# A change to a kernel

A Trainium2 kernel in raw Bass. Each change is traced through the code before it is run; then its result is given, and at the end why.

## The inputs

From the reference program:

~~~python
kernel_name = 'mk_seq_preln_d2_jaxref_r4_515e0a'
~~~

The reference program's inputs, by name, type and shape:

~~~text
L0_attn_x: float32 [4, 1024, 256]
L0_attn_W_in: float32 [256, 1024]
L0_attn_W_A: float32 [512, 16]
L0_attn_W_B: float32 [512, 16]
L0_attn_W_C: float32 [512, 16]
L0_attn_W_out: float32 [512, 256]
L0_attn_norm_w: float32 [512]
L0_ffn_gate_w: float32 [8, 256]
L0_ffn_gate_b: float32 [8]
L0_ffn_w1: float32 [8, 256, 512]
L0_ffn_b1: float32 [8, 512]
L0_ffn_w2: float32 [8, 512, 256]
L0_ffn_b2: float32 [8, 256]
L1_attn_W_qkv: float32 [768, 256]
L1_attn_W_o: float32 [256, 256]
L1_ffn_Wr: float32 [256, 16]
L1_ffn_Wg: float32 [16, 256, 128]
L1_ffn_Wu: float32 [16, 256, 128]
L1_ffn_Wd: float32 [16, 128, 256]
L1_ffn_Sg: float32 [256, 256]
L1_ffn_Su: float32 [256, 256]
L1_ffn_Sd: float32 [256, 256]
~~~

## The kernel

This version passes the check below. Parts that the changes do not touch are left out, as marked.

~~~python
import concourse.bass as bass
from concourse import mybir
from contextlib import ExitStack
FP32 = mybir.dt.float32
FP32R = mybir.dt.float32r
BF16 = mybir.dt.bfloat16
U32 = mybir.dt.uint32
ALU = mybir.AluOpType
ACT = mybir.ActivationFunctionType
AXX = mybir.AxisListType.X
P = 128
H = P // 2
BATCH, SEQ, DM = 4, 1024, 256
TOK = BATCH * SEQ
NT = TOK // P
TPB = SEQ // P
# ... lines 17 to 20 left out
NH, HD = 16, 16
RMS_EPS = 1.1920929e-07
class Chain:
    def __init__(self, eng, sem, per_tile):
        self.eng, self.sem, self.per, self.k, self.base = eng, sem, per_tile, 0, 0
    def at(self, t):
# ... lines 27 to 49 left out
def interleaved(eng, tiles, steps, unroll=2):
    lags = max(lag for lag, _ in steps)
    first = -(-(lags + 2) // unroll) * unroll
    def at(tau):
# ... lines 54 to 56 left out
    for tau in range(first):
        at(tau)
# ... lines 59 to 63 left out
    for tau in range(tiles, tiles + lags):
        at(tau)
# ... lines 66 to 74 left out
    c["one"] = one = sb("one", [P, 1])
# ... lines 76 to 109 left out
def ssm_project(nc, sb, pb, sem, c, x_in, xi_dram, abc_dram, w_in_dram, w_abc_dram, fetch):
# ... lines 111 to 137 left out
    with nc.Block() as block:
# ... lines 139 to 156 left out
        def _(dve):
            chain = Chain(dve, ln_steps, 2)
            def norm(t, k, s):
                dve.wait_ge(x_loaded[s], 16 * k + 16)
                chain.at(t)
# ... lines 162 to 241 left out
def ssm_scan(nc, sb, pb, sem, c, x_in, xi_dram, abc_dram, w_out_dram, norm_w_dram, x1_dram):
    ident, mhalf, one, neg_one, causal4 = c["ident"], c["mhalf"], c["one"], c["neg_one"], c["causal4"]
# ... lines 244 to 271 left out
    ps_s = pb("ps_s", [P, B4, P])
# ... lines 273 to 276 left out
    w_loaded, w_steps, zeroed = sem("b_w_loaded"), sem("b_w_steps"), sem("b_zeroed")
# ... lines 278 to 291 left out
    with nc.Block() as block:
# ... lines 293 to 310 left out
        def _(pool):
            nc.gpsimd.memset(ea[:], 0.0).then_inc(zeroed, 1)
            nc.gpsimd.memset(bx[:], 0.0).then_inc(zeroed, 1)
            nc.gpsimd.memset(diag["c0"][:], 0.0).then_inc(zeroed, 1)
            nc.gpsimd.memset(diag["c1"][:], 0.0).then_inc(zeroed, 1)
            nc.gpsimd.memset(diag["p"][:], 0.0).then_inc(zeroed, 1)
            nc.gpsimd.memset(bsm[:], 0.0).then_inc(zeroed, 1)
            nc.gpsimd.memset(scores[:], 0.0).then_inc(zeroed, 1)
            nc.gpsimd.memset(state[:], 0.0).then_inc(zeroed, 1)
# ... lines 320 to 326 left out
        def _(dve):
            dve.wait_ge(zeroed, 8)
# ... lines 329 to 347 left out
            def keep_scores(ch, k, s):
                wait_apart(dve, c["ready"], (s_done, ch + 1))
                nc.vector.copy_predicated(scores[0:H, s], causal4[0:H].bitcast(U32), ps_s[0:H]).then_inc(scores_ready, 1)
                nc.vector.copy_predicated(scores[H:P, s, :, H:P], causal4[H:P, :, H:P].bitcast(U32),
                                          ps_s[H:P, :, H:P]).then_inc(scores_ready, 1)
# ... lines 353 to 391 left out
        def _(act):
            act.wait_ge(zeroed, 2)
# ... lines 394 to 406 left out
            def copy_bxt(ch, k, s):
                act.wait_ge(bxt_done, ch + 1)
                wait(act, s_done, ch)
                nc.scalar.activation(bxt[:], ps_s[:, 0, :], ACT.Copy).then_inc(bxt_ready, 1)
# ... lines 411 to 426 left out
        def _(pe):
            pe.wait_ge(w_steps, KI)
            pe.wait_ge(zeroed, 8)
# ... lines 430 to 436 left out
            def transpose_bx(ch, k, s):
                pe.wait_ge(bx_ready, 5 * ch + 1)
                wait(pe, scores_ready, 2 * ch)
                nc.tensor.transpose(ps_s[:, 0, :], bx[:].rearrange("p b n -> p (b n)"), ident[:]).then_inc(bxt_done, 1)
# ... lines 441 to 451 left out
            def score(ch, k, s):
                pe.wait_ge(bxt_ready, ch + 1)
                nc.tensor.matmul(ps_s[0:H], bxt[:, 0:H], c0t[:], start=True, stop=True)
                pe.wait_ge(c1t_ready, ch + 1)
                nc.tensor.matmul(ps_s[H:P, :, H:P], bxt[:, H:P], c1t[:], start=True, stop=True).then_inc(s_done, 1)
# ... lines 457 to 490 left out
CAP = TOK + P
G = 2
NG = NT // G
def route(nc, sb, pb, sem, c, name, E, x_dram, xn_dram, gathered, w_gate_dram, gate_b_dram, kept, attn=None, fetch=None):
# ... lines 495 to 518 left out
    both = sb(name + "both", [P, 2, G, E], BF16)
# ... lines 520 to 526 left out
    before = sb(name + "before", [P, P], BF16)
# ... lines 528 to 557 left out
    w_loaded, set_up = sem(name + "w_loaded"), sem(name + "set_up")
# ... lines 559 to 571 left out
    with nc.Block() as block:
        @block.sync
        def _(sp):
# ... lines 575 to 609 left out
            sp.wait_ge(set_up, 9)
# ... lines 611 to 613 left out
            for e in range(E):
                at = sp.value_load(pad_row[0:1, e:e + 1], min_val=e * CAP, max_val=e * CAP + TOK)
                sp.dma_start(gathered[bass.ds(at, P), :], zeros[:]).then_inc(padded, 16)
            sp.wait_ge(padded, 32 * E)
        @block.gpsimd
        def _(pool):
            for tile, value in ((zeros, 0.0), (one_e, 1.0), (before, 1.0), (all_ones, 1.0)):
                nc.gpsimd.memset(tile[:], value).then_inc(set_up, 1)
            for tile, step, n in ((experts, 1, E), (free_row, CAP, E), (region, CAP, E), (index, 1, n_list)):
                nc.gpsimd.iota(tile[:], pattern=[[step, n]], base=0, channel_multiplier=0,
                               allow_small_or_imprecise_dtypes=True).then_inc(set_up, 1)
            pool.wait_ge(set_up, 8)
            nc.gpsimd.affine_select(out=before[:], in_=before[:], compare_op=ALU.is_gt, fill=0.0, base=0,
                                    pattern=[[1, P]], channel_multiplier=-1).then_inc(set_up, 1)
# ... lines 628 to 641 left out
        def _(dve):
# ... lines 643 to 650 left out
            def normalise(g, k, s):
# ... lines 652 to 658 left out
                norm_chain.at(g)
# ... lines 660 to 674 left out
            def choose(g, k, s):
                top_chain.at(g)
# ... lines 677 to 699 left out
            def place(g, k, s):
                place_chain.at(g)
# ... lines 702 to 712 left out
            dve.wait_ge(set_up, 9)
            pipeline(dve, NG, [nothing, scale, normalise, nothing, choose, place], order=(5, 4, 2, 1))
            chain = Chain(dve, list_steps, 19)
            chain.at(0)
# ... lines 717 to 747 left out
        def _(pe):
            pe.wait_ge(set_up, 9)
# ... lines 750 to 800 left out
def run_experts(nc, sb, pb, sem, c, name, E, gathered, outputs, kept, up, down, weights):
# ... lines 802 to 826 left out
    with nc.Block() as block:
# ... lines 828 to 835 left out
        def _(pe):
# ... lines 837 to 842 left out
            at = {}
            def look_up(t, k, s):
                at["up"] = entry(pe, t, 0, E - 1)
            def look_down(t, k, s):
                at["down"] = entry(pe, t, 0, E - 1)
            def go_up(t, k, s):
                e = at["up"]
# ... lines 850 to 860 left out
            def go_down(t, k, s):
                e = at["down"]
# ... lines 863 to 915 left out
def project_qkv(nc, sb, pb, sem, c, x_dram, outputs, kept, sum_dram, w_qkv_dram, rope_dram, qkt_dram, v_dram):
# ... lines 917 to 953 left out
    with nc.Block() as block:
# ... lines 955 to 1002 left out
        def _(dve):
            norm_chain = Chain(dve, ln_steps, 2)
            def norm(t, k, s):
# ... lines 1006 to 1014 left out
                norm_chain.at(t)
# ... lines 1016 to 1021 left out
                nc.vector.tensor_scalar(xn[:, s, :], x2[:, s, :], mean_var[:, s, 0:1], rstd[:, s:s + 1],
                                        ALU.subtract, ALU.mult).then_inc(xn_ready, 1)
            def turn(t, k, s):
                dve.wait_ge(qkv_done, t + 1)
                dve.wait_ge(rope_loaded[s], 16 * k + 16)
                wait(dve, qk_ready, t - 1)
                heads = ps_qkv[s][:, 0:QK].rearrange("p (h d) -> p h d", d=HD)
                pairs = ps_qkv[s][:, 0:QK].rearrange("p (h d two) -> p h d two", two=2, d=HD // 2)
                out = by_sin[:, s, :].rearrange("p (h d two) -> p h d two", two=2, d=HD // 2)
                sin = rope[:, s, 1, :].rearrange("p (d two) -> p d two", two=2)
                nc.vector.tensor_tensor(by_cos[:, s, :].rearrange("p (h d) -> p h d", d=HD), heads,
                                        rope[:, s, 0, :].unsqueeze(1).broadcast_to([P, 2 * NH, HD]), ALU.mult).then_inc(roped, 1)
                for i in range(2):
                    nc.vector.tensor_tensor(out[:, :, :, i], pairs[:, :, :, 1 - i],
                                            sin[:, :, i].unsqueeze(1).broadcast_to([P, 2 * NH, HD // 2]), ALU.mult).then_inc(roped, 1)
            def copy_lo(t, k, s):
                dve.wait_ge(lot_done, t + 1)
                wait(dve, qk_stored[s], 16 * k)
                nc.vector.tensor_copy(qkt[:, s, 4:8, :], ps_t[1][:]).then_inc(qkt_ready, 1)
            interleaved(dve, NT, [(2, norm), (5, turn), (7, copy_lo)])
        @block.scalar
        def _(act):
            def copy_xn(t, k, s):
                act.wait_ge(xnt_done, t + 1)
                wait(act, qkv_done, t - 1)
                nc.scalar.activation(xnt[:, s], ps_xnt[:], ACT.Copy).then_inc(xnt_ready, 1)
            def copy_v(t, k, s):
                act.wait_ge(qkv_done, t + 1)
                act.wait_ge(roped, 3 * t + 3)
                wait(act, v_stored[s], 16 * k)
                nc.scalar.activation(v_t[:, s, :], ps_qkv[s][:, QK:], ACT.Copy).then_inc(v_ready, 1)
            def round_qk(t, k, s):
                act.wait_ge(qk_ready, t + 1)
                wait(act, hit_done, t - 1)
                wait(act, lo_ready, t - 1)
                nc.scalar.activation(hi[:, s, :], qk[:, s, :], ACT.Copy).then_inc(hi_ready, 1)
            def copy_hi(t, k, s):
                act.wait_ge(hit_done, t + 1)
                wait(act, qk_stored[s], 16 * k)
                nc.scalar.activation(qkt[:, s, 0:4, :], ps_t[0][:], ACT.Copy).then_inc(qkt_ready, 1)
            interleaved(act, NT, [(3, copy_xn), (6, round_qk), (7, copy_hi), (5, copy_v)])
        @block.tensor
        def _(pe):
            pe.wait_ge(w_loaded, 16)
            def transpose_x(t, k, s):
                pe.wait_ge(xn_ready, t + 1)
                wait(pe, xnt_ready, t)
                for j in range(KD):
                    last = nc.tensor.transpose(ps_xnt[:, j, :], xn[:, s, j * P:(j + 1) * P], ident[:])
                last.then_inc(xnt_done, 1)
            def project(t, k, s):
                pe.wait_ge(xnt_ready, t + 1)
                wait(pe, roped, 3 * (t - 1))
                wait(pe, v_ready, t - 1)
                for n0, n1 in ((0, QK), (QK, 3 * DM)):
                    for j in range(KD):
                        last = nc.tensor.matmul(ps_qkv[s][:, n0:n1], xnt[:, s, j, :], w[:, j, n0:n1], start=(j == 0), stop=(j == KD - 1))
                last.then_inc(qkv_done, 1)
            def transpose_qk(t, k, s):
                pe.wait_ge(hi_ready, t + 1)
                wait(pe, qkt_ready, 2 * t)
                for j in range(4):
                    last = nc.tensor.transpose(ps_t[0][:, j, :], hi[:, s, j * P:(j + 1) * P].bitcast(FP32), ident[:])
                last.then_inc(hit_done, 1)
                pe.wait_ge(lo_ready, t + 1)
                for j in range(4):
                    last = nc.tensor.transpose(ps_t[1][:, j, :], lo[:, s, j * P:(j + 1) * P], ident[:])
                last.then_inc(lot_done, 1)
            interleaved(pe, NT, [(3, transpose_x), (7, transpose_qk), (4, project)])
PAIRS = NH // 2
RINGQ = 4
QW = 2 * P
SUM_ROW = HD
def attention(nc, sb, pb, sem, c, qkt_dram, v_dram, heads_dram):
    ident = c["ident"]
    pairs = BATCH * PAIRS
    NC = TPB
    VR = HD + 1
    KS = 4 * HD
    STC = 4 * P
# ... lines 1102 to 1109 stand in the diff
    ident_b = sb("t_ident_b", [P, P], BF16)
    row_max = sb("t_row_max", [P, 2, 2 * NC])
    neg_max = sb("t_neg_max", [2 * NC, 2, P], FP32R)
    probs = sb("t_probs", [P, 2, 2, area])
    att = sb("t_att", [P, 2, 2 * QW])
    ps_s = [pb(f"t_ps_s{i}", [P, NC * P]) for i in range(2)]
    ps_st = [pb(f"t_ps_st{i}", [P, STC]) for i in range(2)]
    ps_max = pb("t_ps_max", [2 * NC, P])
    ps_o = pb("t_ps_o", [P, 2 * QW])
    units = [u for i in range(NC) for u in ((0, NC - 1 - i), (1, i))]
    chunks = []
    for at in range(0, area, STC):
        pieces = []
        for kc in range(NC):
            lo, hi = max(at, starts[kc]), min(at + STC, starts[kc] + (NC - kc) * P)
            if lo < hi:
                pieces.append((kc, kc * P + lo - starts[kc], lo - at, hi - lo))
        chunks.append(pieces)
    lanes = []
    for g in range(4):
        full, part = [], []
        for head, quarter in ((0, 3 - g), (1, g)):
            for kc in range(2 * quarter + 2):
                q0 = max(quarter * QW, kc * P)
                width = (quarter + 1) * QW - q0
                (full if width == QW else part).append((head, kc, q0, width, head * QW + q0 - quarter * QW))
        lanes.append(full + part)
# ... lines 1137 to 1144 stand in the diff
    (v_loaded, vs_ready, s_done, unit_ready, maxt_done, neg_ready, st_done, exp_ready, masked, av_done, att_ready) = (
        sem("t_" + n) for n in ("v_loaded", "vs_ready", "s_done", "unit_ready", "maxt_done", "neg_ready", "st_done",
                                "exp_ready", "masked", "av_done", "att_ready"))
    def live(p):
        return 0 <= p < pairs
    with nc.Block() as block:
        @block.sync
        def _(sp):
            def load(p):
                s, first = p % RINGQ, (p % PAIRS) * 2 * HD
                cols = bass.ts(p // PAIRS, SEQ)
                wait(sp, st_done, NX * (p - RINGQ) + NX)
                for part in range(4):
                    for dst, which, hl in ((qs, 0, part % 2), (ks, 1, part // 2)):
                        rows = hl * 2 * DM + which * DM + first
                        sp.dma_start(dst[part * HD:(part + 1) * HD, 2 * s:2 * s + 2, :].bitcast(FP32),
                                     qkt_dram[rows:rows + 2 * HD, cols].rearrange("(h d) t -> d h t", h=2)).then_inc(qk_loaded[s], 16)
            def load_v(b):
                wait(sp, vs_ready, b)
# ... lines 1164 to 1176 stand in the diff
                    load(tick + 1)
                if live(tick) and tick % PAIRS == 0:
                    load_v(tick // PAIRS)
                if live(tick - 4):
                    store(tick - 4)
                if live(tick - 1):
                    row(tick - 1)
            for s in range(2):
# ... lines 1185 to 1194 stand in the diff
                                    pattern=[[-1, P]], channel_multiplier=1).then_inc(set_up, 1)
            def values(b):
                pool.wait_ge(v_loaded, 16 * b + 16)
                wait(pool, av_done, NR * PAIRS * (b - 1))
                for kc in range(NC):
                    last = nc.gpsimd.tensor_copy(vs[:, b % 2, kc, :, 0:HD], v_raw[:, kc, :].rearrange("p (h d) -> p h d", d=HD))
                last.then_inc(vs_ready, 1)
            def mask(p):
                for head in range(2):
                    for kc in range(NC):
                        pool.wait_ge(exp_ready, NX * p + NST * head + starts[kc] // STC + 1)
                        diag = probs[:, p % 2, head, starts[kc]:starts[kc] + P]
                        nc.gpsimd.affine_select(out=diag, in_=diag, compare_op=ALU.is_ge, fill=0.0, base=0,
                                                pattern=[[1, P]], channel_multiplier=-1).then_inc(masked, 1)
            for tick in range(pairs + 2):
                if live(tick) and tick % PAIRS == 0:
                    values(tick // PAIRS)
                if live(tick - 2):
                    mask(tick - 2)
# ... lines 1214 to 1223 stand in the diff
                    dve.wait_ge(s_done, NU * p + i + 1)
                    nc.vector.reduce_max(row_max[:, p % 2, head * NC + qc:head * NC + qc + 1],
                                         ps_s[i % 2][:, 0:(qc + 1) * P], AXX).then_inc(unit_ready, 1)
        @block.scalar
        def _(act):
            def negate(p):
                act.wait_ge(maxt_done, p + 1)
                if p >= 2:
                    act.wait_ge(row_loaded[(p - 2) % RINGQ], 16 * ((p - 2) // RINGQ + 1))
                nc.scalar.activation(neg_max[:, p % 2, :], ps_max[:], ACT.Copy, scale=-1.0).then_inc(neg_ready, 1)
            def exponentials(p, i):
                act.wait_ge(st_done, NX * p + i + 1)
                if i == 0:
                    wait(act, av_done, NR * (p - 1))
                base = (i % NST) * STC
                nc.scalar.activation(probs[:, p % 2, i // NST, base:base + STC], ps_st[i % 2][:], ACT.Exp,
                                     scale=HD ** -0.5).then_inc(exp_ready, 1)
            def take_out(p):
                act.wait_ge(av_done, NR * p + NR)
                if p >= 2:
                    act.wait_ge(stored[p % 2], 16 * (p // 2))
                nc.scalar.activation(att[:, p % 2, :], ps_o[:], ACT.Copy).then_inc(att_ready, 1)
            for tick in range(pairs + 4):
                for i in range(NX):
                    if live(tick - 2):
                        exponentials(tick - 2, i)
                    if i == 0 and live(tick - 4):
                        take_out(tick - 4)
                    if i == 3 and live(tick - 1):
# ... lines 1253 to 1259 stand in the diff
                at = 2 * (p % RINGQ) + head
                if i == 0:
                    pe.wait_ge(qk_loaded[p % RINGQ], 128 * (p // RINGQ + 1))
                wait(pe, unit_ready, NU * p + i - 1)
# ... lines 1264 to 1270 stand in the diff
            def transpose_max(p):
                pe.wait_ge(unit_ready, NU * p + NU)
                wait(pe, neg_ready, p)
                nc.tensor.transpose(ps_max[:], row_max[:, p % 2, :], ident[:]).then_inc(maxt_done, 1)
            def chunk(p, i):
                at = 2 * (p % RINGQ) + i // NST
                if i == 0:
                    pe.wait_ge(row_loaded[p % RINGQ], 16 * (p // RINGQ + 1))
                wait(pe, exp_ready, NX * p + i - 1)
                for kc, q0, col, width in chunks[i % NST]:
                    last = nc.tensor.matmul(ps_st[i % 2][:, col:col + width], ks[:, at, kc * P:(kc + 1) * P], qs[:, at, q0:q0 + width],
                                            start=True, stop=True)
                last.then_inc(st_done, 1)
            def average(p, r):
                if r == 0:
                    pe.wait_ge(vs_ready, p // PAIRS + 1)
                    wait(pe, att_ready, p)
                pe.wait_ge(masked, 2 * NC * p + max(NC * head + min(kc + 2, NC) for head, kc, *_ in (lane[r] for lane in lanes)))
                for g, lane in enumerate(lanes):
                    head, kc, q0, width, col = lane[r]
                    at = starts[kc] + q0 - kc * P
                    last = nc.tensor.matmul(ps_o[32 * g:32 * g + VR, col:col + width],
                                            vs[:, (p // PAIRS) % 2, kc, 2 * (p % PAIRS) + head, :],
                                            probs[:, p % 2, head, at:at + width],
                                            start=(r == 0), stop=(r == NR - 1), skip_group_check=True)
                last.then_inc(av_done, 1)
            for tick in range(pairs + 3):
                for i in range(NX):
                    if live(tick - 2):
                        chunk(tick - 2, i)
                    if i == 2 and live(tick - 1):
                        transpose_max(tick - 1)
                    if i < NU and live(tick):
                        unit(tick, i)
                    if i in avg_at and live(tick - 3):
                        for r in avg_at[i]:
                            average(tick - 3, r)
FS = 256
def finish(nc, sb, pb, sem, c, x_dram, xn_dram, outputs, kept, sg_dram, su_dram, sd_dram, out_dram):
    ident = c["ident"]
    w_up = sb("f_w_up", [P, KD, 2 * FS])
    w_down = sb("f_w_down", [P, FS // P, DM])
    x_t = sb("f_x", [P, 2, DM])
    xn = sb("f_xn", [P, 2, DM])
    idx = sb("f_idx", [P, 2, 2], U32)
    prob = sb("f_prob", [P, 2, 2])
    ye = [sb(f"f_ye{i}", [P, 2, DM]) for i in range(2)]
    one_more = sb("f_one_more", [P, 2, DM])
    routed = sb("f_routed", [P, 2, DM])
    y = sb("f_y", [P, 2, DM])
    xnt = sb("f_xnt", [P, 2, KD, P])
    sig = sb("f_sig", [P, 2, FS])
    gated = sb("f_gated", [P, 2, FS])
    h = sb("f_h", [P, 2, FS])
    ht = sb("f_ht", [P, 2, FS // P, P])
    ps_x = pb("f_ps_x", [P, KD, P])
    ps_h = [pb(f"f_ps_h{s}", [P, 2 * FS]) for s in range(2)]
    ps_ht = pb("f_ps_ht", [P, FS // P, P])
    ps_y = pb("f_ps_y", [P, DM])
    w_loaded = sem("f_w_loaded")
    x_loaded = [sem(f"f_x_loaded{s}") for s in range(2)]
    xn_loaded = [sem(f"f_xn_loaded{s}") for s in range(2)]
    gathered = c["moved"]["f_gathered"]
    stored = [sem(f"f_stored{s}") for s in range(2)]
    idx_ready, sum_steps, routed_ready, xt_done, xt_ready, h_done, sig_ready, gated_ready, h_ready, ht_done, ht_ready, \
        y_done, y_ready = (sem("f_" + n) for n in (
            "idx_ready", "sum_steps", "routed_ready", "xt_done", "xt_ready", "h_done", "sig_ready", "gated_ready", "h_ready",
            "ht_done", "ht_ready", "y_done", "y_ready"))
    with nc.Block() as block:
        @block.sync
        def _(sp):
            sp.dma_start(w_up[:, :, 0:FS], sg_dram.rearrange("(k p) n -> p k n", p=P)).then_inc(w_loaded, 16)
            sp.dma_start(w_up[:, :, FS:2 * FS], su_dram.rearrange("(k p) n -> p k n", p=P)).then_inc(w_loaded, 16)
            sp.dma_start(w_down[:], sd_dram.rearrange("(k p) n -> p k n", p=P)).then_inc(w_loaded, 16)
            def load_xn(t, k, s):
                wait_apart(sp, c["ready"], (xt_done, t - 1))
                sp.dma_start(xn[:, s, :], xn_dram[bass.ts(t, P), :]).then_inc(xn_loaded[s], 16)
            def load_x(t, k, s):
                wait_apart(sp, c["ready"], (routed_ready, t - 1))
                sp.dma_start(x_t[:, s, :], x_dram[bass.ts(t, P), :]).then_inc(x_loaded[s], 16)
# ... lines 1351 to 1434 left out
def build(nc, x, w_in, w_abc, w_out, norm_w, gate_w, gate_b, w1, b1, w2, b2, w_qkv, w_o, rope, w_route, w_gu, w_d,
# ... lines 1436 to 1452 left out
        sb = lambda n, s, d=FP32: own.enter_context(nc.sbuf_tensor(name + n, s, d))
# ... lines 1454 to 1463 left out
    with ExitStack() as whole:
        keep = lambda n, s, d=FP32: whole.enter_context(nc.sbuf_tensor(n, s, d))
        sem = lambda n: whole.enter_context(nc.semaphore(n))
# ... lines 1467 to 1530 left out
def kernel(**inputs):
# ... lines 1532 to 1537 left out
    angle = _np.arange(SEQ, dtype=_np.float32)[:, None] / freq[None, :].astype(_np.float32)
    cos, sin = _np.cos(angle), _np.sin(angle)
    rope = _np.concatenate([_np.repeat(cos, 2, axis=1), _np.stack([-sin, sin], axis=-1).reshape(SEQ, HD)], axis=1)
# ... lines 1541 to 1562 left out
~~~

## The check

Each version is built for the chip and then run in the instruction-level simulator with its race detector on. The run must end, and the outputs must be finite and agree with the reference within bounds. A version can fail by a data race, a semaphore race, a deadlock, NaN or inf, wrong values, a read of memory that it has not written, or a refusal by the build. The simulator fills memory that was never written with NaN and refuses most reads of bytes that still belong to an earlier tile. The race detector takes semaphore waits and drains, with what follows from them, as order. Queue order serves between TensorE's matmuls and transposes, except in the row-tile case below; on another engine it does not order a compute instruction's write after an earlier compute instruction's read, whatever the distance. It also counts as data races, when nothing orders them, two engines on one PSUM bank and 32-partition quadrant, reads included; two matmuls from different row tiles of one tiling mode into one bank and quadrant; and two Pool instructions in which different Q7 cores both read or both write the same 16 partitions, the cores being counted from each operand's start partition. A wait on an engine's compute instruction covers its earlier compute instructions. Most reads of SBUF or PSUM bytes last written under another tensor's name are refused, padding included.

## Change 1, to the kernel above

~~~diff
--- before.py
+++ after.py
@@ -1102,8 +1102,9 @@
     area = sum((NC - kc) * P for kc in range(NC))
     starts = [sum((NC - k) * P for k in range(kc)) for kc in range(NC)]
     NST = area // STC
-    ks = sb("t_ks", [KS + 2, 2 * RINGQ, SEQ], FP32R)
-    qs = sb("t_qs", [KS + 2, 2 * RINGQ, SEQ], FP32R)
+    MAX_ROW = 96
+    ks = sb("t_ks", [P, 2 * RINGQ, SEQ], FP32R)
+    qs = sb("t_qs", [P, 2 * RINGQ, SEQ], FP32R)
     v_raw = sb("t_v_raw", [P, NC, DM])
     vs = sb("t_vs", [P, 2, NC, NH, VR])
     later = sb("t_later", [P, P], BF16)
@@ -1137,8 +1138,8 @@
     NR = len(lanes[0])
     NU = len(units)
     NX = 2 * NST
-    avg_at = {4: range(0, 5), 12: range(5, 10)}
-    filled, set_up = sem("t_filled"), sem("t_set_up")
+    avg_at = {2: (0,), 4: (1,), 5: (2,), 7: (3,), 8: (4,), 10: (5,), 12: (6,), 13: (7,), 15: (8,), 16: (9,)}
+    zeroed, q_zeroed, filled, set_up = sem("t_zeroed"), sem("t_q_zeroed"), sem("t_filled"), sem("t_set_up")
     qk_loaded = [sem(f"t_qk_loaded{s}") for s in range(RINGQ)]
     row_loaded = [sem(f"t_row_loaded{s}") for s in range(RINGQ)]
     stored = [sem(f"t_stored{s}") for s in range(2)]
@@ -1164,13 +1165,15 @@
                 sp.dma_start(v_raw[:], v_dram[bass.ts(b, SEQ), :].rearrange("(c p) d -> p c d", p=P)).then_inc(v_loaded, 16)
             def row(p):
                 s = p % RINGQ
+                if p == 0:
+                    sp.wait_ge(filled, 6)
+                    sp.wait_ge(q_zeroed, 1)
                 sp.wait_ge(neg_ready, p + 1)
-                sp.dma_start(qs[KS + 1:KS + 2, 2 * s:2 * s + 2, :].bitcast(FP32).rearrange("o h (c q) -> o (h c) q", c=NC),
+                sp.dma_start(qs[MAX_ROW:MAX_ROW + 1, 2 * s:2 * s + 2, :].bitcast(FP32).rearrange("o h (c q) -> o (h c) q", c=NC),
                              neg_max[:, p % 2, :].bitcast(FP32)).then_inc(row_loaded[s], 16)
             def store(p):
                 sp.wait_ge(att_ready, p + 1)
                 sp.dma_start(heads_dram[p], att[:, p % 2, :]).then_inc(stored[p % 2], 16)
-            sp.wait_ge(filled, 7)
             load(0)
             for tick in range(pairs + 5):
                 if live(tick + 1):
@@ -1185,10 +1188,12 @@
                 sp.wait_ge(stored[s], 16 * (pairs // 2))
         @block.gpsimd
         def _(pool):
+            nc.gpsimd.memset(qs[KS:P].bitcast(FP32), 0.0).then_inc(q_zeroed, 1)
+            pool.wait_ge(q_zeroed, 1)
             nc.gpsimd.memset(later[:], 0.0).then_inc(filled, 1)
             nc.gpsimd.memset(ident_b[:], 0.0).then_inc(filled, 1)
             nc.gpsimd.memset(vs[:], 1.0).then_inc(filled, 1)
-            pool.wait_ge(filled, 7)
+            pool.wait_ge(filled, 6)
             nc.gpsimd.affine_select(out=later[:], in_=later[:], compare_op=ALU.is_ge, fill=-1.0e30, base=0,
                                     pattern=[[-1, P]], channel_multiplier=1).then_inc(set_up, 1)
             nc.gpsimd.affine_select(out=ident_b[:], in_=ident_b[:], compare_op=ALU.not_equal, fill=1.0, base=0,
@@ -1214,10 +1219,11 @@
         @block.vector
         def _(dve):
             nc.vector.memset(ps_o[:], 0.0).then_inc(filled, 1)
-            nc.vector.memset(ks[KS:KS + 2].bitcast(FP32), 1.0).then_inc(filled, 1)
-            nc.vector.memset(qs[KS:KS + 2].bitcast(FP32), 0.0).then_inc(filled, 1)
             nc.vector.memset(row_max[:], 0.0).then_inc(filled, 1)
-            dve.wait_ge(filled, 7)
+            nc.vector.memset(ks[KS:P].bitcast(FP32), 0.0).then_inc(zeroed, 1)
+            dve.wait_ge(zeroed, 1)
+            nc.vector.memset(ks[MAX_ROW:MAX_ROW + 1].bitcast(FP32), 1.0).then_inc(filled, 1)
+            dve.wait_ge(filled, 6)
             for p in range(pairs):
                 wait(dve, maxt_done, p - 1)
                 for i, (head, qc) in enumerate(units):
@@ -1253,7 +1259,8 @@
                         negate(tick - 1)
         @block.tensor
         def _(pe):
-            pe.wait_ge(filled, 7)
+            pe.wait_ge(filled, 6)
+            pe.wait_ge(q_zeroed, 1)
             pe.wait_ge(set_up, 2)
             def unit(p, i):
                 head, qc = units[i]
@@ -1264,7 +1271,7 @@
                 width = (qc + 1) * P
                 for k0 in range(0, width, STC):
                     k1 = min(k0 + STC, width)
-                    last = nc.tensor.matmul(ps_s[i % 2][:, k0:k1], qs[0:KS + 1, at, qc * P:(qc + 1) * P], ks[0:KS + 1, at, k0:k1],
+                    last = nc.tensor.matmul(ps_s[i % 2][:, k0:k1], qs[0:MAX_ROW, at, qc * P:(qc + 1) * P], ks[0:MAX_ROW, at, k0:k1],
                                             start=True, stop=k1 < width)
                 last = nc.tensor.matmul(ps_s[i % 2][:, qc * P:width], ident_b[:], later[:], start=False, stop=True)
                 last.then_inc(s_done, 1)
~~~

### Trace

1. The hunks in order.
   - `ks` and `qs` grow from 66 to 128 partitions, and `MAX_ROW = 96` is new.
   - `avg_at` spreads the ten averages over ten positions. Semaphores `zeroed` and `q_zeroed` are added.
   - `row` writes row 96 instead of 65, with two new waits at p == 0. The SP wait on `filled` before `load(0)` is removed.
   - Pool gains a memset of `qs[KS:P]` with a wait, and its `filled` threshold becomes 6.
   - DVE loses the memset of `qs`, and zeroes `ks[64:128]` before setting `ks[96]` to 1.0.
   - PE waits `filled` 6 and `q_zeroed` 1.
   - `unit` contracts over rows 0:96 instead of 0:65.

2. Shapes. HD = 16 gives KS = 64. Each of `ks` and `qs` is 8 × 1024 × 4 = 32 KiB per partition before and after. The allocator reserves those bytes on all partitions, so SBUF use does not grow. The DVE and Pool memsets start at partition 64 with 64 partitions, and at 96 with one. All are quadrant starts, in SBUF, with 4-byte elements. The matmuls start at partition 0 with K = 96 or 128, within the array. Two more semaphores are taken; the total in use stands in left-out lines.

3. Do all increments add up to 6? Pool gives `later`, `ident_b`, `vs`: 3. DVE gives `ps_o`, `row_max`, `ks[96]`: 3. The total is exactly 6, so a wait for 6 needs every one of them and no other mix can meet it. `zeroed` and `q_zeroed` have one increment each. DVE waits only on its own `zeroed` before its third increment, and Pool waits only on its own `q_zeroed` before its three. No cycle exists here.

4. Is the 1.0 in `ks[96]` ordered after the zero over it? `dve.wait_ge(zeroed, 1)` stands between them. PE's wait for `filled` 6 includes the increment of the `ks[96]` memset, which followed the wait on `zeroed`. So both writes to `ks` precede every PE read.

5. Could two Pool instructions collide by core? The memset of `qs[64:128]` counts cores from partition 64, so core 0 writes 64–79. The memset of `later[:]` has core 4 write 64–79. Different cores write the same 16 partitions, which would be reported if unordered. `pool.wait_ge(q_zeroed, 1)` stands directly between them. The Trainium skill's GPSIMD page says that a wait on the producer's completion semaphore is what orders the cores. The following three memsets all start at partition 0, so their cores agree, and the affine_selects come after `filled` 6. This closes.

6. SP now issues `load(0)` and `load(1)` before any memset may have finished. Their destinations are `part * HD:(part + 1) * HD`, parts 0 to 3: partitions 0–63. The memsets cover 64–127. No byte is shared. As for memory of the preceding phase, DVE and Pool memsets already start this block with no wait, so the order against that phase likely does not rest on the removed wait. The final waits of the preceding phase are left out.

7. `row(0)` writes `qs[96:97, 0:2]`, over bytes that Pool zeroed. `q_zeroed` 1 is waited just before it, on SP; later rows follow it on SP. The old row 65 was outside `unit`'s 0:65, and row 96 is outside `unit`'s 0:96, so `unit(p + 1)` running beside `row(p)` never reads it. Against the reader `chunk(p - 4)`: p = 4 uses slot 0 again. `load(4)` waited `st_done` 18 × 0 + 18 = 18, all chunks of pair 0, before `row(4)` on the same sequencer. This is ordered.

8. Are all rows read by `chunk` written? `ks[:, at, ...]` and `qs[:, at, ...]` now mean 128 rows. Rows 0–63 come from the loads, rows 64–127 from the memsets over all 8 slots, and row 96 of `qs` from `row`. PE waits `filled`, `q_zeroed`, `qk_loaded` 128 (16 DMAs are not needed: 4 parts × 2 = 8 DMAs × 16 = 128) and `row_loaded`. The added products are 0 × 0, except row 96 with 1.0 × (−max), which is the old row 65's product. In `unit`, rows 64–95 add 0, as old row 64 added 1 × 0. The values stay.

9. The new `avg_at`. area = 36 × 128 = 4608, NST = 9, NX = 18, NU = 16. Lane length: (8 − 2g) + (2g + 2) = 10 = NR. Keys 2 to 16 are all below 18, and r runs 0 to 9 once each, in order. `av_done` still rises by 10 per pair.

10. Does starting at i = 2 break the order on `ps_o`? `average(p, 0)` waits `att_ready` p, so `take_out(p - 1)` has read the bank. Take tick 4, p = 1: PE issues chunk(2, 0..2), transpose_max(3), unit(4, 2), then waits `att_ready` 1. ACT at tick 4 runs exponentials(2, 0), then take_out(0), which needs `av_done` 10, produced in PE tick 3. ACT's next exponential needs only chunks already issued. `masked` for pair 1 needs exponentials of pair 1, whose chunks were issued in PE tick 3. No instruction waited for lies behind the wait.

11. Probabilities' two slots: exponentials(p', 0) waits `av_done` 10(p' − 1), which is the averages through pair p' − 2, finished in the preceding PE tick. At p' = 2 that is 10, and at the last pair p' = 31 it is 300. The last averages, pair 31, run at tick 34 = pairs + 2, inside `range(35)`. `values(b)` waits 80(b − 1), also from earlier ticks. `negate` at i == 3 needs transpose_max issued at PE i = 2 before the average, so it is not held by it.

12. Does the spread disturb accumulation? Start is only at r = 0, for each of four column quadrants. The Trainium skill's PSUM page says `first_mm` clears bits only in the output's bank and quadrants. The matmuls now placed between go to `ps_s` and `ps_st`. PSUM holds 4 + 2 + 1 + 1 = 8 banks, so none shares `ps_o`'s bank. The first lane entry clears its quadrant, and the second head's columns find clear bits and overwrite, as before.

13. Weighing. No fault emerged. The riskiest new access is the Pool memset of `qs` from partition 64, next to full-partition memsets and under `row`'s DMA. `pool.wait_ge(q_zeroed, 1)` and `sp.wait_ge(q_zeroed, 1)` close both sides. What remains is the unseen semaphore total. The forecast is a pass.

Verdict before the run: it passes the check (chance of passing: 90 in 100).

### Result

The version passed the check. It also gave the right result on a Trainium2 chip.

## Why change 1 passed

A near version failed with a data race:

~~~text
RaceCondition: Serialization hazard (Pool instruction with Q7 core 4 writing SBUF partitions 64-79 then Pool instruction with Q7 core 0 writing SBUF partitions 64-79): the earlier instruction is Pool instruction #445 and engine Pool is only synchronized with Pool instructions through #443 when the current instruction issues; two Q7 cores both reading, or both writing, the same 16 SBUF partitions at the same time can corrupt data and hang the Pool engine (seen on trn2 hardware). Make the Pool engine wait for the earlier instruction's completion before it issues the current one.
Earlier instruction:
[cut]
~~~

From that version to this one (the hunks that bear on the fault; 3 others are left out):

~~~diff
--- before.py
+++ after.py
@@ -1139,5 +1140,5 @@
     NX = 2 * NST
     avg_at = {2: (0,), 4: (1,), 5: (2,), 7: (3,), 8: (4,), 10: (5,), 12: (6,), 13: (7,), 15: (8,), 16: (9,)}
-    zeroed, filled, set_up = sem("t_zeroed"), sem("t_filled"), sem("t_set_up")
+    zeroed, q_zeroed, filled, set_up = sem("t_zeroed"), sem("t_q_zeroed"), sem("t_filled"), sem("t_set_up")
     qk_loaded = [sem(f"t_qk_loaded{s}") for s in range(RINGQ)]
     row_loaded = [sem(f"t_row_loaded{s}") for s in range(RINGQ)]
@@ -1166,7 +1167,8 @@
                 s = p % RINGQ
                 if p == 0:
-                    sp.wait_ge(filled, 7)
+                    sp.wait_ge(filled, 6)
+                    sp.wait_ge(q_zeroed, 1)
                 sp.wait_ge(neg_ready, p + 1)
-                sp.dma_start(qs[KS + 1:KS + 2, 2 * s:2 * s + 2, :].bitcast(FP32).rearrange("o h (c q) -> o (h c) q", c=NC),
+                sp.dma_start(qs[MAX_ROW:MAX_ROW + 1, 2 * s:2 * s + 2, :].bitcast(FP32).rearrange("o h (c q) -> o (h c) q", c=NC),
                              neg_max[:, p % 2, :].bitcast(FP32)).then_inc(row_loaded[s], 16)
             def store(p):
@@ -1187,9 +1189,10 @@
         @block.gpsimd
         def _(pool):
+            nc.gpsimd.memset(qs[KS:P].bitcast(FP32), 0.0).then_inc(q_zeroed, 1)
+            pool.wait_ge(q_zeroed, 1)
             nc.gpsimd.memset(later[:], 0.0).then_inc(filled, 1)
             nc.gpsimd.memset(ident_b[:], 0.0).then_inc(filled, 1)
-            nc.gpsimd.memset(qs[KS:P].bitcast(FP32), 0.0).then_inc(filled, 1)
             nc.gpsimd.memset(vs[:], 1.0).then_inc(filled, 1)
-            pool.wait_ge(filled, 7)
+            pool.wait_ge(filled, 6)
             nc.gpsimd.affine_select(out=later[:], in_=later[:], compare_op=ALU.is_ge, fill=-1.0e30, base=0,
                                     pattern=[[-1, P]], channel_multiplier=1).then_inc(set_up, 1)
@@ -1257,5 +1260,6 @@
         @block.tensor
         def _(pe):
-            pe.wait_ge(filled, 7)
+            pe.wait_ge(filled, 6)
+            pe.wait_ge(q_zeroed, 1)
             pe.wait_ge(set_up, 2)
             def unit(p, i):
~~~

The change most easily breaks where Pool takes over zeroing `qs[KS:P]`. That operand starts at partition 64, so core 0 writes partitions 64-79. The memsets of `later`, `ident_b` and `vs` start at partition 0, so their core 4 writes 64-79.

The near version issued the `qs` memset after `ident_b` and before `vs`, with no wait between them. Its message names core 4 writing 64-79, then core 0 writing 64-79. The pair is likely `ident_b` then `qs`; the printed part of the message names no tensors. The destinations are different tensors, so the hazard lies in the cores sharing partitions. The unwaited `qs` then `vs` order has the same fault in reverse.

Here the `qs` memset comes first, and `pool.wait_ge(q_zeroed, 1)` stands before `later`. The three remaining memsets all start at partition 0 and agree on their cores. The rule comes from the message; the skill's GPSIMD page agrees that consecutive Pool instructions are no barrier between cores.

Moving that increment out leaves three on Pool and three on DVE, so `filled` reaches exactly 6. SP and PE also wait for `q_zeroed`, before `row(0)` writes row 96 and before the matmuls read `qs`.

The trace in hindsight. The forecast was right. Step 5 decided it: it found core 0 against core 4 on partitions 64–79 and closed the pair with the `q_zeroed` wait, which the near version's message confirms.

Step 11 is false where it says `negate` "is not held by it". On ACT, `exponentials(tick - 2, 3)` precedes `negate`, and its chunk 3 is issued by PE after the average at i = 2. `negate` is therefore held behind that average, without a cycle, because the average does not need it.

The semaphore total in step 2 and the preceding phase's final waits in step 6 rested on left-out lines. The pass settles both for this check.

To carry over. When a Pool memset of a partition slice starting at 64 joins full-partition Pool memsets, count the cores from each operand's start and look for a completion wait or a drain between it and any such memset before or after it, even where the tensors differ.
